# A change to a kernel

A Trainium2 kernel in raw Bass for eight cores. Each change is traced through the code before it is run; then its result is given, and at the end why.

## The inputs

From the reference program:

~~~python
kernel_name = 'mk_recurrent_d1_jaxref_4096_8803b8'
def setup_inputs(seed: int = 0):
    np.random.seed(seed)
    _w = jnp.asarray
    def _L0_attn_setup():
        import jax, jax.numpy as jnp
        import numpy as np
        EMBED = 4096
        H = 32
        KV = 8
        D = EMBED // H
        REP = H // KV
        def _rope(t, cos, sin):
            t = t.reshape(*t.shape[:-1], 2, D // 2)
            t1, t2 = (t[..., 0, :], t[..., 1, :])
            return jnp.concatenate([t1 * cos - t2 * sin, t1 * sin + t2 * cos], axis=-1)
        key = jax.random.key(seed)
        ks = jax.random.split(key, 7)
        B, S = (1, 2048)
        x = jax.random.normal(ks[0], (B, S, EMBED), dtype=jnp.float32)
        wq = jax.random.normal(ks[1], (EMBED, EMBED), dtype=jnp.float32) * 0.02
        bq = jax.random.normal(ks[2], (EMBED,), dtype=jnp.float32) * 0.02
        wk = jax.random.normal(ks[3], (EMBED, KV * D), dtype=jnp.float32) * 0.02
        bk = jax.random.normal(ks[4], (KV * D,), dtype=jnp.float32) * 0.02
        wv = jax.random.normal(ks[5], (EMBED, KV * D), dtype=jnp.float32) * 0.02
        bv = jax.random.normal(ks[6], (KV * D,), dtype=jnp.float32) * 0.02
        return {'x': x, 'wq': wq, 'bq': bq, 'wk': wk, 'bk': bk, 'wv': wv, 'bv': bv}
    _L0_attn_in = _L0_attn_setup()
    def _L0_ffn_setup():
        import jax, jax.numpy as jnp
        import numpy as np
        def sparsemax(z):
            E = z.shape[-1]
            z_sorted = -jnp.sort(-z, axis=-1)
            z_cum = jnp.cumsum(z_sorted, axis=-1)
            k = jnp.arange(1, E + 1, dtype=z.dtype)
            support = 1.0 + k * z_sorted > z_cum
            k_z = jnp.sum(support, axis=-1, keepdims=True)
            tau_sum = jnp.take_along_axis(z_cum, k_z.astype(jnp.int32) - 1, axis=-1)
            tau = (tau_sum - 1.0) / k_z.astype(z.dtype)
            return jnp.maximum(z - tau, 0.0)
        key = jax.random.key(seed)
        ks = jax.random.split(key, 6)
        B, S, D_IN, D_OUT, E, R = (8, 2048, 4096, 4096, 8, 16)
        x = jax.random.normal(ks[0], (B, S, D_IN), dtype=jnp.float32)
        W_base = jax.random.normal(ks[1], (D_OUT, D_IN), dtype=jnp.float32) * D_IN ** (-0.5)
        b_base = jax.random.normal(ks[2], (D_OUT,), dtype=jnp.float32) * 0.01
        W_router = jax.random.normal(ks[3], (E, D_IN), dtype=jnp.float32) * D_IN ** (-0.5)
        b_router = jnp.zeros((E,), dtype=jnp.float32)
        lora_A = jax.random.normal(ks[4], (E, D_IN, R), dtype=jnp.float32) * D_IN ** (-0.5)
        lora_B = jnp.zeros((E, R, D_OUT), dtype=jnp.float32)
        return {'x': x, 'W_base': W_base, 'b_base': b_base, 'W_router': W_router, 'b_router': b_router, 'lora_A': lora_A, 'lora_B': lora_B}
    _L0_ffn_in = _L0_ffn_setup()
    _d = {
        "L0_attn_x": _L0_attn_in["x"],
        "L0_attn_wq": _L0_attn_in["wq"],
        "L0_attn_bq": _L0_attn_in["bq"],
        "L0_attn_wk": _L0_attn_in["wk"],
        "L0_attn_bk": _L0_attn_in["bk"],
        "L0_attn_wv": _L0_attn_in["wv"],
        "L0_attn_bv": _L0_attn_in["bv"],
        "L0_ffn_W_base": _L0_ffn_in["W_base"],
        "L0_ffn_b_base": _L0_ffn_in["b_base"],
        "L0_ffn_W_router": _L0_ffn_in["W_router"],
        "L0_ffn_b_router": _L0_ffn_in["b_router"],
        "L0_ffn_lora_A": _L0_ffn_in["lora_A"],
        "L0_ffn_lora_B": _L0_ffn_in["lora_B"],
    }
    _x0 = _d["L0_attn_x"]
    _d["L0_attn_x"] = jax.random.normal(jax.random.fold_in(jax.random.key(seed), 1), (4, 2048, 4096), dtype=_x0.dtype)
    del _x0
    return _d
~~~

## The kernel

This version passes the check below.

~~~python
import numpy as np
from contextlib import ExitStack
import concourse.bass as bass
import concourse.mybir as mybir
from concourse.bass_utils import run_bass_kernel_spmd
F32 = mybir.dt.float32
BF16 = mybir.dt.bfloat16
AF = mybir.ActivationFunctionType
ALU = mybir.AluOpType
AX = mybir.AxisListType.X
DM = 4096
SEQ = 2048
NH = 16
NKV = 4
NT = 16
RSC = 0.08838834764831843
GUARD = (1.02 * RSC) ** 2
PRO = 64
FILLS = [("K", 0, b) for b in range(4)] + [("Q", 0, b) for b in range(4)]
for _h in range(NH):
    FILLS += [("G", _h, b) for b in range(4)]
    if _h % 4 == 1 and _h // 4 < 3:
        FILLS += [("K", _h // 4 + 1, b) for b in range(4)]
    if _h < NH - 1:
        FILLS += [("Q", _h + 1, b) for b in range(4)]
NMM = {"K": 32, "Q": 32, "G": 33}
COST = {"K": 1, "Q": 1, "G": 1}
def plan():
    steps = [[] for _ in range(PRO + 64 * NH)]
    done = [0] * len(FILLS)
    def spread(which, at):
        total = sum(NMM[FILLS[f][0]] * COST[FILLS[f][0]] for f in which)
        spent, k, j = 0, 0, 0
        for i, st in enumerate(at):
            while k < len(which) and spent * len(at) < total * (i + 1):
                f = which[k]
                kind = FILLS[f][0]
                need = (total * (i + 1) - spent * len(at) + COST[kind] * len(at) - 1) // (COST[kind] * len(at))
                n = min(NMM[kind] - j, max(1, need))
                steps[st].append((f, j, j + n))
                spent += n * COST[kind]
                j += n
                if j == NMM[kind]:
                    done[f] = st
                    k, j = k + 1, 0
    spread(list(range(8)), list(range(PRO)))
    f0 = 8
    for h in range(NH):
        n = 4 + (4 if h % 4 == 1 and h // 4 < 3 else 0) + (4 if h < NH - 1 else 0)
        base = PRO + 64 * h
        if h < NH - 1:
            spread(list(range(f0, f0 + n)), list(range(base, base + 64)))
        else:
            for b in range(4):
                spread([f0 + b], list(range(base + (0, 10, 24, 38)[b], base + (10, 24, 38, 52)[b])))
        f0 += n
    return steps, done
STEPS, DONE = plan()
ROPES = [f for f in range(len(FILLS)) if FILLS[f][0] != "G"]
GATES = [f for f in range(len(FILLS)) if FILLS[f][0] == "G"]
ROPE_OF = {f: i for i, f in enumerate(ROPES)}
GATE_OF = {(FILLS[f][1], FILLS[f][2]): i for i, f in enumerate(GATES)}
ROPE_Q = {(FILLS[f][1], FILLS[f][2]): i for i, f in enumerate(ROPES) if FILLS[f][0] == "Q"}
def at_step(fills, later, first=0):
    out = {}
    for i, f in enumerate(fills):
        out.setdefault(DONE[f] + later + (first if DONE[f] < PRO else 0), []).append(i)
    return out
ROPE_EV, ROPE_DO, ROPE_SQ = at_step(ROPES, 1), at_step(ROPES, 2), at_step(ROPES, 5)
ROPE_PT, ROPE_NM, ROPE_MX = at_step(ROPES, 6), at_step(ROPES, 8, 4), at_step(ROPES, 9, 4)
GATE_U, GATE_T, GATE_Y = at_step(GATES, 1), at_step(GATES, 3), at_step(GATES, 4)
LAST = PRO + 64 * NH + 10
BLOCKS = [FILLS[f][:2] for f in range(0, len(FILLS), 4)]
NB = len(BLOCKS)
BLOCK_AT = {}
for _w in range(2, NB):
    BLOCK_AT.setdefault(DONE[4 * (_w - 2) + 3] + 1, []).append(_w)
def av_steps(n):
    i = n % 16
    if n == 64 * NH:
        return [n - 3, n - 2, n - 1]
    if i == 0:
        return [n - 3, n - 2, n - 1] if n else []
    return [n - 3] if i >= 3 else []
def build_nc():
    nc = bass.Bass("TRN2", target_bir_lowering=False)
    xb = nc.dram_tensor("xb", [SEQ, DM], F32, kind="ExternalInput").ap()
    xr = nc.dram_tensor("xr", [64, 128, 512], F32, kind="ExternalInput").ap()
    wvp = nc.dram_tensor("wvp", [128, 32 * 512], F32, kind="ExternalInput").ap()
    law = nc.dram_tensor("law", [128, 32 * 136], F32, kind="ExternalInput").ap()
    wblk = nc.dram_tensor("wblk", [NB, 128, 33 * 128], F32, kind="ExternalInput").ap()
    bq2 = nc.dram_tensor("bq2", [128, NH], F32, kind="ExternalInput").ap()
    bk2 = nc.dram_tensor("bk2", [128, NKV], F32, kind="ExternalInput").ap()
    bb2 = nc.dram_tensor("bb2", [128, NH], F32, kind="ExternalInput").ap()
    bvr = nc.dram_tensor("bvr", [1, 512], F32, kind="ExternalInput").ap()
    brr = nc.dram_tensor("brr", [1, 8], F32, kind="ExternalInput").ap()
    cosf = nc.dram_tensor("cosf", [128, SEQ], F32, kind="ExternalInput").ap()
    ssin = nc.dram_tensor("ssin", [128, SEQ], F32, kind="ExternalInput").ap()
    i128 = nc.dram_tensor("i128", [128, 128], F32, kind="ExternalInput").ap()
    m32 = nc.dram_tensor("m32", [128, 128], F32, kind="ExternalInput").ap()
    out = nc.dram_tensor("out", [64, 128, 512], F32, kind="ExternalOutput").ap()
    es = ExitStack()
    SB = lambda n, sh, d: es.enter_context(nc.sbuf_tensor(n, sh, d))
    with es:
        xnt = SB("xnt", [128, 4 * 32 * 512], BF16)
        vt = SB("vt", [128, 16 * 4 * 130], BF16)
        ar = SB("ar", [128, 32000], BF16)
        c_id = SB("c_id", [128, 128], BF16)
        c_m32 = SB("c_m32", [128, 128], BF16)
        c_bq = SB("c_bq", [128, NH], F32)
        c_bk = SB("c_bk", [128, NKV], F32)
        c_bb = SB("c_bb", [128, NH], F32)
        c_br = SB("c_br", [128, 8], F32)
        c_eps = SB("c_eps", [128, 1], F32)
        c_scr = SB("c_scr", [128, 1], F32)
        kmx = SB("kmx", [128, 4], F32)
        part = SB("part", [128, 32], BF16)
        nmx = SB("nmx", [128, 2], F32)
        kmax2 = SB("kmax2", [128, 2], F32)
        qmx = SB("qmx", [128, 8], F32)
        bnd2 = SB("bnd2", [128, 8], F32)
        c_half = SB("c_half", [128, 1], F32)
        root = SB("root", [128, 8], F32)
        cneg = SB("cneg", [128, 8], F32)
        rz = SB("rz", [128, 4], F32)
        bank = [es.enter_context(nc.psum_tensor(f"pb{i}", [128, 512], F32)) for i in range(8)]
        xn4 = xnt[:].rearrange("p (tb fc c) -> p tb fc c", tb=4, c=512)
        vt4 = vt[:].rearrange("p (t k c) -> p t k c", t=16, c=130)
        def b16(o, n):
            return ar[:, o // 2:o // 2 + n]
        def f32(o, n):
            return ar[:, o // 2:o // 2 + 2 * n].bitcast(F32)
        wslot = [b16(0, 4224), b16(8448, 4224)]
        c_cos, c_sin = b16(16896, 2048), b16(20992, 2048)
        qch = [b16(25088 + 1024 * i, 512) for i in range(5)]
        qraw, qsw = b16(30208, 512), b16(31232, 512)
        exps = [b16(32256 + 1024 * i, 512) for i in range(4)]
        ych = [b16(36352 + 1024 * i, 512) for i in range(4)]
        turned, wide, wideT = b16(44544, 512), f32(45568, 32), f32(45696, 32)
        ubuf, tbuf, prod = f32(40448, 512), f32(42496, 512), f32(44544, 512)
        xo = [f32(46592, 512), f32(48640, 512)]
        yfeat = b16(50688, 512)
        hwT = b16(51712, 2048)
        kt = [b16(55808, 2048), b16(59904, 2048)]
        wv4 = b16(0, 16384).rearrange("p (k fc c) -> p k fc c", k=4, c=128)
        xs = [b16(32768, 4096), b16(40960, 4096), b16(51712, 4096)]
        bvrow = f32(49152, 512)
        law3 = b16(32768, 4352).rearrange("p (fc c) -> p fc c", c=136)
        bst = f32(60416, 48)
        mv = f32(60608, 2)
        sdv, rsd, nmr = f32(60616, 1), f32(60620, 1), f32(60624, 1)
        htok = b16(59904, 2048)
        zl, rv, mf = f32(41984, 128), f32(42496, 128), f32(43008, 128)
        tau, sr, cnt, rc = f32(43520, 16), f32(43584, 16), f32(43648, 16), f32(43712, 16)
        z3, rv3, mf3 = (a.rearrange("p (t c) -> p t c", c=8) for a in (zl, rv, mf))
        sem = lambda n: es.enter_context(nc.semaphore(n))
        s_cst, s_id, s_m32, s_law, s_cs = sem("s_cst"), sem("s_id"), sem("s_m32"), sem("s_law"), sem("s_cs")
        s_x = [sem("s_x0"), sem("s_x1"), sem("s_x2")]
        s_wv = [sem(f"s_wv{i}") for i in range(4)]
        s_w = [sem("s_w0"), sem("s_w1")]
        s_xl = [sem("s_xl0"), sem("s_xl1")]
        s_out = [sem("s_out0"), sem("s_out1")]
        s_yt = sem("s_yt")
        s_tr, s_v, s_lg, s_fill, s_s, s_av = sem("s_tr"), sem("s_v"), sem("s_lg"), sem("s_fill"), sem("s_s"), sem("s_av")
        s_prt = sem("s_prt")
        s_nrm, s_htr = sem("s_nrm"), sem("s_htr")
        s_fev = [sem("s_fev0"), sem("s_fev1")]
        s_sd, s_tev, s_exp, s_sq, s_t, s_hwT = sem("s_sd"), sem("s_tev"), sem("s_exp"), sem("s_sq"), sem("s_t"), sem("s_hwT")
        s_ini, s_var, s_xn, s_vadd, s_lev, s_hw = sem("s_ini"), sem("s_var"), sem("s_xn"), sem("s_vadd"), sem("s_lev"), sem("s_hw")
        s_rope, s_nmax, s_bq, s_y, s_avf, s_res = sem("s_rope"), sem("s_nmax"), sem("s_bq"), sem("s_y"), sem("s_avf"), sem("s_res")
        s_root, s_bnd = sem("s_root"), sem("s_bnd")
        block = es.enter_context(nc.Block())
        @block.gpsimd
        def _(e):
            def x_load(t):
                e.dma_start(out=xs[t % 3], in_=xb[128 * t:128 * t + 128, :]).then_inc(s_x[t % 3], 16)
            def wv_load(k):
                e.dma_start(out=wv4[:, k, :, :].rearrange("p fc c -> p (fc c)"),
                            in_=wvp[:, 4096 * k:4096 * k + 4096]).then_inc(s_wv[k], 16)
            x_load(0)
            e.dma_start(out=c_id[:], in_=i128).then_inc(s_id, 16)
            e.dma_start(out=c_m32[:], in_=m32).then_inc(s_m32, 16)
            x_load(1)
            wv_load(0)
            x_load(2)
            wv_load(1)
            for t in range(3, NT):
                e.wait_ge(s_tr, 4 * (t - 2))
                x_load(t)
                if t < 5:
                    wv_load(t - 1)
            e.wait_ge(s_tr, 4 * NT)
            e.dma_start(out=law3.rearrange("p fc c -> p (fc c)"), in_=law).then_inc(s_law, 16)
            e.wait_ge(s_v, NT)
            e.dma_start(out=wslot[0], in_=wblk[0]).then_inc(s_w[0], 16)
            e.dma_start(out=c_cos, in_=cosf).then_inc(s_cs, 16)
            e.dma_start(out=c_sin, in_=ssin).then_inc(s_cs, 16)
            e.dma_start(out=wslot[1], in_=wblk[1]).then_inc(s_w[1], 16)
            for st in range(LAST):
                for r in ROPE_MX.get(st, ()):
                    kind, h, b = FILLS[ROPES[r]]
                    if kind == "Q":
                        u = 4 * h + b
                        e.wait_ge(s_bq, u + 1)
                        e.tensor_tensor(root[:, u % 8:u % 8 + 1], bnd2[:, u % 8:u % 8 + 1], c_half[:],
                                        ALU.pow).then_inc(s_root, 1)
                        e.wait_ge(s_root, u + 1)
                        e.tensor_scalar(cneg[:, u % 8:u % 8 + 1], root[:, u % 8:u % 8 + 1], -1.0, None,
                                        ALU.mult).then_inc(s_bnd, 1)
                for w in BLOCK_AT.get(st, ()):
                    e.wait_ge(s_fill, 4 * (w - 2) + 4)
                    e.dma_start(out=wslot[w % 2], in_=wblk[w]).then_inc(s_w[w % 2], 16)
        @block.sync
        def _(e):
            e.dma_start(out=c_bq[:], in_=bq2).then_inc(s_cst, 16)
            e.dma_start(out=c_bk[:], in_=bk2).then_inc(s_cst, 16)
            e.dma_start(out=c_bb[:], in_=bb2).then_inc(s_cst, 16)
            e.dma_start(out=c_br[:], in_=brr.partition_broadcast(128)).then_inc(s_cst, 16)
            e.dma_start(out=bvrow, in_=bvr.partition_broadcast(128)).then_inc(s_cst, 16)
            e.wait_ge(s_vadd, NT)
            for u in range(2):
                e.dma_start(out=xo[u], in_=xr[u]).then_inc(s_xl[u], 16)
            for st in range(LAST):
                n = st - PRO
                for g in GATE_Y.get(st, ()):
                    e.wait_ge(s_y, g + 1)
                    if g >= 1:
                        e.wait_ge(s_yt, 16 * g)
                    if g >= 4:
                        e.wait_ge(s_avf, g - 3)
                    e.dma_start_transpose(out=ych[g % 4].rearrange("p (t c) -> p t c", c=128), in_=yfeat).then_inc(s_yt, 16)
                if n % 16 == 1 and 1 < n <= 64 * NH + 1:
                    u = n // 16 - 1
                    e.wait_ge(s_res, u + 1)
                    e.dma_start(out=out[u], in_=xo[u % 2]).then_inc(s_out[u % 2], 16)
                    if u + 2 < 64:
                        e.wait_ge(s_out[u % 2], 16 * (u // 2 + 1))
                        e.dma_start(out=xo[u % 2], in_=xr[u + 2]).then_inc(s_xl[u % 2], 16)
            e.wait_ge(s_out[0], 16 * 32)
            e.wait_ge(s_out[1], 16 * 32)
        @block.vector
        def _(e):
            e.memset(vt4[:, :, :, 128:130], 2.0)
            e.memset(c_half[:], 0.5)
            e.memset(c_eps[:], 1e-5).then_inc(s_ini, 1)
            def vadd(t):
                e.wait_ge(s_v, t + 1)
                if t == 0:
                    e.wait_ge(s_cst, 80)
                e.tensor_tensor(vt4[:, t, :, 0:128], bank[4 + t % 4][:].rearrange("p (k c) -> p k c", c=128),
                                bvrow.rearrange("p (k c) -> p k c", c=128), ALU.add).then_inc(s_vadd, 1)
            for t in range(NT):
                x = xs[t % 3]
                e.wait_ge(s_x[t % 3], 16 * (t // 3 + 1))
                for i in range(8):
                    e.bn_stats(bst[:, 6 * i:6 * i + 6], x[:, 512 * i:512 * i + 512])
                e.drain()
                e.bn_aggr(mv, bst).then_inc(s_var, 1)
                e.wait_ge(s_sd, t + 1)
                e.reciprocal(rsd, sdv)
                e.drain()
                e.tensor_scalar(nmr, mv[:, 0:1], rsd, -1.0, ALU.mult, ALU.mult)
                e.drain()
                e.tensor_scalar(x, x, rsd, nmr, ALU.mult, ALU.add).then_inc(s_xn, 1)
                if t == 4:
                    vadd(0)
                if t == 5:
                    vadd(1)
                    vadd(2)
                if t >= 5:
                    vadd(t - 2)
            vadd(NT - 2)
            vadd(NT - 1)
            for t in range(NT):
                e.wait_ge(s_lg, t + 1)
                e.tensor_tensor(z3[:, t, :], bank[t % 2][:, 128:136], c_br[:], ALU.add)
                e.tensor_copy(htok[:, 128 * t:128 * t + 128], bank[t % 2][:, 0:128]).then_inc(s_lev, 1)
            tau_b = tau.unsqueeze(2).to_broadcast([128, 16, 8])
            def sparse_first():
                e.drain()
                e.reduce_sum(tau, z3, axis=AX)
                e.drain()
                e.tensor_scalar(tau, tau, -1.0, 0.125, ALU.add, ALU.mult)
            def sparse_turn():
                e.drain()
                e.tensor_tensor(rv3, z3, tau_b, ALU.subtract)
                e.drain()
                e.tensor_scalar(rv, rv, 0.0, None, ALU.max)
                e.drain()
                e.tensor_scalar(mf, rv, 1e30, 1.0, ALU.mult, ALU.min)
                e.reduce_sum(sr, rv3, axis=AX)
                e.drain()
                e.reduce_sum(cnt, mf3, axis=AX)
                e.drain()
                e.reciprocal(rc, cnt)
                e.drain()
                e.scalar_tensor_tensor(out=sr, in0=sr, scalar=-1.0, in1=rc, op0=ALU.add, op1=ALU.mult)
                e.drain()
                e.tensor_tensor(tau, tau, sr, ALU.add)
            def sparse_end():
                e.drain()
                e.tensor_tensor(rv3, z3, tau_b, ALU.subtract)
                e.drain()
                e.tensor_scalar(rv, rv, 0.0, None, ALU.max)
                e.drain()
                h3 = htok.rearrange("p (g c) -> p g c", c=16)
                e.tensor_tensor(h3, h3, rv.unsqueeze(2).to_broadcast([128, 128, 16]), ALU.mult).then_inc(s_hw, 1)
            def finish(u):
                h, b = u // 4, u % 4
                e.wait_ge(s_av, 16 * (u + 1))
                e.wait_ge(s_yt, 16 * (GATE_OF[(h, b)] + 1))
                e.wait_ge(s_xl[u % 2], 16 * (u // 2 + 1))
                for k in range(2):
                    zc = bank[3 + k][:].rearrange("p (i c) -> p i c", c=256)[:, :, 128]
                    e.reciprocal(rz[:, 2 * k:2 * k + 2], zc)
                e.drain()
                if u >= 1:
                    e.wait_ge(s_res, u)
                for i in range(4):
                    mm = e.scalar_tensor_tensor(out=prod[:, 128 * i:128 * i + 128],
                                                in0=bank[3 + i // 2][:, 256 * (i % 2):256 * (i % 2) + 128],
                                                scalar=rz[:, i:i + 1], in1=ych[b][:, 128 * i:128 * i + 128],
                                                op0=ALU.mult, op1=ALU.mult)
                mm.then_inc(s_avf, 1)
                e.drain()
                e.tensor_tensor(xo[u % 2], prod, xo[u % 2], ALU.add).then_inc(s_res, 1)
            def rope(r):
                f = ROPES[r]
                kind, h, b = FILLS[f]
                e.wait_ge(s_fev[f % 2], f // 2 + 1)
                if r == 0:
                    e.wait_ge(s_cs, 32)
                if r >= 1:
                    e.wait_ge(s_prt, r)
                e.tensor_copy(qsw[0:64, :], qraw[64:128, :])
                e.tensor_copy(qsw[64:128, :], qraw[0:64, :])
                e.drain()
                e.tensor_tensor(qraw, qraw, c_cos[:, 512 * b:512 * b + 512], ALU.mult)
                e.tensor_tensor(qsw, qsw, c_sin[:, 512 * b:512 * b + 512], ALU.mult)
                e.drain()
                if kind == "Q":
                    c = 4 * h + b
                    if c >= 5:
                        e.wait_ge(s_s, 16 * (c - 4))
                    dst = qch[c % 5]
                else:
                    if h >= 2:
                        e.wait_ge(s_s, 256 * (h - 1))
                    dst = kt[h % 2][:, 512 * b:512 * b + 512]
                e.tensor_tensor(dst, qraw, qsw, ALU.add).then_inc(s_rope, 1)
            def norm_part(r, ends):
                e.wait_ge(s_sq, r + 1)
                if ends:
                    e.wait_ge(s_res, ends)
                if r >= 1:
                    e.wait_ge(s_prt, r)
                if r >= 2:
                    e.wait_ge(s_nrm, r - 1)
                e.transpose(turned, qsw)
                e.drain()
                with nc.allow_low_precision(reason="quarter sums of the squares in the norm bound, as the squares"):
                    e.reduce_sum(part[:, 16 * (r % 2):16 * (r % 2) + 16], turned.rearrange("p (b j) -> p b j", j=32),
                                 axis=AX).then_inc(s_prt, 1)
            def norm_max(r, ends):
                kind, h, b = FILLS[ROPES[r]]
                e.wait_ge(s_nrm, r + 1)
                if ends:
                    e.wait_ge(s_res, ends)
                e.reduce_max(nmx[:, r % 2:r % 2 + 1], bank[7][:, 0:16], axis=AX).then_inc(s_nmax, 1)
                e.drain()
                e.tensor_copy(wide, nmx[:, r % 2:r % 2 + 1].to_broadcast([128, 32]))
                e.drain()
                e.transpose(wideT, wide)
                e.drain()
                if kind == "K":
                    e.reduce_max(kmx[:, b:b + 1], wideT, axis=AX)
                    if b == 3:
                        e.drain()
                        e.reduce_max(kmax2[:, h % 2:h % 2 + 1], kmx[:], axis=AX)
                else:
                    u = 4 * h + b
                    e.reduce_max(qmx[:, u % 8:u % 8 + 1], wideT, axis=AX)
                    e.drain()
                    e.tensor_scalar(bnd2[:, u % 8:u % 8 + 1], qmx[:, u % 8:u % 8 + 1], kmax2[:, h // 4 % 2:h // 4 % 2 + 1], GUARD,
                                    ALU.mult, ALU.mult).then_inc(s_bq, 1)
            def gate_u(g):
                f = GATES[g]
                h = FILLS[f][1]
                e.wait_ge(s_fill, f + 1)
                if g >= 1:
                    e.wait_ge(s_y, g)
                e.tensor_scalar(ubuf, bank[5 + f % 2][:], c_bb[:, h:h + 1], None, ALU.add).then_inc(s_fev[f % 2], 1)
            def gate_y(g):
                e.wait_ge(s_t, g + 1)
                if g >= 1:
                    e.wait_ge(s_yt, 16 * g)
                e.scalar_tensor_tensor(out=yfeat, in0=tbuf, scalar=1.0, in1=ubuf,
                                       op0=ALU.add, op1=ALU.mult).then_inc(s_y, 1)
            for st in range(LAST):
                n = st - PRO
                if n % 16 == 1 and 1 < n <= 64 * NH + 1:
                    finish(n // 16 - 1)
                if st == 0:
                    sparse_first()
                if st in range(2, 42, 5):
                    sparse_turn()
                if st == 44:
                    sparse_end()
                for g in GATE_U.get(st, ()):
                    gate_u(g)
                for g in GATE_Y.get(st, ()):
                    gate_y(g)
                for r in ROPE_DO.get(st, ()):
                    rope(r)
                ends = min(max((n - 1) // 16, 0), 64)
                for r in ROPE_PT.get(st, ()):
                    norm_part(r, ends)
                for r in ROPE_MX.get(st, ()):
                    norm_max(r, ends)
        @block.scalar
        def _(e):
            e.wait_ge(s_ini, 1)
            e.activation(c_scr[:], c_eps[:], AF.Sqrt, bias=c_eps[:], scale=1.0)
            for t in range(NT):
                e.wait_ge(s_var, t + 1)
                e.activation(sdv, mv[:, 1:2], AF.Sqrt, bias=c_eps[:], scale=1.0).then_inc(s_sd, 1)
                tb, c0 = t // 4, 128 * (t % 4)
                for i in range(4):
                    e.wait_ge(s_tr, t * 4 + i + 1)
                    e.copy(xn4[:, tb, 8 * i:8 * i + 8, c0:c0 + 128],
                           bank[i][:].bitcast(BF16).rearrange("p (fc c) -> p fc c", c=128)).then_inc(s_tev, 1)
            for st in range(LAST):
                n = st - PRO
                if 0 <= n < 64 * NH:
                    u = n // 16
                    if n % 16 == 0:
                        e.wait_ge(s_bnd, u + 1)
                    e.wait_ge(s_s, n + 1)
                    if n >= 4:
                        e.wait_ge(s_av, n - 3)
                    e.activation(exps[n % 4], bank[n % 3][:], AF.Exp, bias=cneg[:, u % 8:u % 8 + 1],
                                 scale=RSC).then_inc(s_exp, 1)
                for r in ROPE_EV.get(st, ()):
                    f = ROPES[r]
                    kind, h, b = FILLS[f]
                    e.wait_ge(s_fill, f + 1)
                    if r == 0:
                        e.wait_ge(s_cst, 80)
                    else:
                        e.wait_ge(s_rope, r)
                    e.activation(qraw, bank[5 + f % 2][:], AF.Identity,
                                 bias=(c_bq if kind == "Q" else c_bk)[:, h:h + 1], scale=1.0).then_inc(s_fev[f % 2], 1)
                for g in GATE_T.get(st, ()):
                    f = GATES[g]
                    e.wait_ge(s_fev[f % 2], f // 2 + 1)
                    if g >= 1:
                        e.wait_ge(s_y, g)
                    e.activation(tbuf, ubuf, AF.Tanh, bias=0.0, scale=0.5).then_inc(s_t, 1)
                for r in ROPE_SQ.get(st, ()):
                    kind, h, b = FILLS[ROPES[r]]
                    e.wait_ge(s_rope, r + 1)
                    src = qch[(4 * h + b) % 5] if kind == "Q" else kt[h % 2][:, 512 * b:512 * b + 512]
                    e.activation(qsw, src, AF.Square, bias=0.0, scale=1.0).then_inc(s_sq, 1)
                if st == 50:
                    for k in range(2):
                        e.wait_ge(s_htr, k + 1)
                        e.copy(hwT[:, 1024 * k:1024 * k + 1024], bank[3 + k][:].bitcast(BF16)).then_inc(s_hwT, 1)
        @block.tensor
        def _(e):
            def tile_of(t):
                return xn4[:, t // 4, :, 128 * (t % 4):128 * (t % 4) + 128]
            def turn(t):
                if t == 0:
                    e.wait_ge(s_id, 16)
                e.wait_ge(s_xn, t + 1)
                for i in range(4):
                    if t >= 1:
                        e.wait_ge(s_tev, 4 * (t - 1) + i + 1)
                    pt = bank[i][:].bitcast(BF16)
                    for j in range(8):
                        fc = 8 * i + j
                        mm = e.transpose(pt[:, 128 * j:128 * j + 128], xs[t % 3][:, 128 * fc:128 * fc + 128], c_id[:])
                    mm.then_inc(s_tr, 1)
            def value(t, k, n):
                e.wait_ge(s_tev, 4 * t + 4)
                e.wait_ge(s_wv[k + n - 1], 16)
                if t >= 4:
                    e.wait_ge(s_vadd, t - 3)
                for fc in range(32):
                    mm = e.matmul(bank[4 + t % 4][:, 128 * k:128 * (k + n)], tile_of(t)[:, fc, :],
                                  wv4[:, k:k + n, fc, :], start=fc == 0, stop=fc == 31)
                if k + n == 4:
                    mm.then_inc(s_v, 1)
            turn(0)
            value(0, 0, 1)
            turn(1)
            value(1, 0, 1)
            value(0, 1, 1)
            turn(2)
            value(1, 1, 1)
            value(2, 0, 1)
            value(2, 1, 1)
            value(0, 2, 1)
            value(1, 2, 1)
            turn(3)
            value(2, 2, 1)
            value(3, 0, 1)
            value(3, 1, 1)
            value(3, 2, 1)
            value(0, 3, 1)
            turn(4)
            value(1, 3, 1)
            value(2, 3, 1)
            value(3, 3, 1)
            for t in range(4, NT):
                if t + 1 < NT:
                    turn(t + 1)
                value(t, 0, 4)
            e.wait_ge(s_law, 16)
            for t in range(NT):
                if t >= 2:
                    e.wait_ge(s_lev, t - 1)
                else:
                    e.wait_ge(s_tev, 4 * NT)
                for fc in range(32):
                    mm = e.matmul(bank[t % 2][:, 0:136], tile_of(t)[:, fc, :], law3[:, fc, :], start=fc == 0, stop=fc == 31)
                mm.then_inc(s_lg, 1)
            def fill(f, j0, j1):
                kind, h, b = FILLS[f]
                w = f // 4
                ps = bank[5 + f % 2]
                wt = wslot[w % 2]
                if j0 == 0:
                    if f % 4 == 0:
                        e.wait_ge(s_w[w % 2], 16 * (w // 2 + 1))
                    if f == 0:
                        e.wait_ge(s_vadd, NT)
                    elif f == 1:
                        e.wait_ge(s_vadd, NT)
                    else:
                        e.wait_ge(s_fev[f % 2], f // 2)
                for j in range(j0, j1):
                    if kind == "G":
                        if f == GATES[0] and j == 32:
                            e.wait_ge(s_hwT, 2)
                        mm = e.matmul(ps[:], wt[:, 128 * j:128 * j + 128],
                                      xn4[:, b, j, :] if j < 32 else hwT[:, 512 * b:512 * b + 512],
                                      start=j == 0, stop=j == 32)
                    else:
                        mm = e.matmul(ps[:], wt[:, 128 * j:128 * j + 128], xn4[:, b, j, :], start=j == 0, stop=j == 31)
                if j1 == NMM[kind]:
                    mm.then_inc(s_fill, 1)
            def values(m):
                u, i = m // 16, m % 16
                e.wait_ge(s_exp, m + 1)
                if m == 0:
                    e.wait_ge(s_hwT, 2)
                elif i == 0:
                    e.wait_ge(s_avf, u)
                for k in range(4):
                    mm = e.matmul(bank[3 + k // 2][:, 256 * (k % 2):256 * (k % 2) + 129],
                                  exps[m % 4][:, 128 * k:128 * k + 128], vt4[:, i, u // 16, 0:129],
                                  start=i == 0 and k % 2 == 0, stop=i == 15, skip_group_check=True)
                mm.then_inc(s_av, 1)
            for st in range(PRO + 64 * NH + 1):
                n = st - PRO
                if 0 <= n < 64 * NH:
                    u, i = n // 16, n % 16
                    h, b = u // 4, u % 4
                    if i == 0:
                        e.wait_ge(s_rope, ROPE_Q[(h, b)] + 1)
                    if n < 3:
                        e.wait_ge(s_lev, NT)
                    else:
                        e.wait_ge(s_exp, n - 2)
                    e.matmul(bank[n % 3][:], kt[h // 4 % 2][:, 128 * i:128 * i + 128], qch[u % 5],
                             start=True, stop=True).then_inc(s_s, 1)
                if st < PRO + 64 * NH:
                    for f, j0, j1 in STEPS[st]:
                        fill(f, j0, j1)
                for r in ROPE_NM.get(st, ()):
                    e.wait_ge(s_prt, r + 1)
                    if r >= 1:
                        e.wait_ge(s_nmax, r)
                    else:
                        e.wait_ge(s_m32, 16)
                        e.wait_ge(s_lev, NT)
                    e.matmul(bank[7][:, 0:16], c_m32[:], part[:, 16 * (r % 2):16 * (r % 2) + 16],
                             start=True, stop=True).then_inc(s_nrm, 1)
                if st == 48:
                    e.wait_ge(s_hw, 1)
                    for t in range(NT):
                        mm = e.transpose(bank[3 + t // 8][:].bitcast(BF16)[:, 128 * (t % 8):128 * (t % 8) + 128],
                                         htok[:, 128 * t:128 * t + 128], c_id[:])
                        if t % 8 == 7:
                            mm.then_inc(s_htr, 1)
                if n >= 0:
                    for m in av_steps(n):
                        values(m)
    return nc
def _host_consts():
    inv = 10000.0 ** (-(np.arange(0, 128, 2, dtype=np.float64) / 128.0))
    t = np.arange(SEQ, dtype=np.float64)
    ang = inv[:, None] * t[None, :]
    cos = np.cos(ang)
    sin = np.sin(ang)
    return dict(cosf=np.concatenate([cos, cos], 0).astype(np.float32),
                ssin=np.concatenate([-sin, sin], 0).astype(np.float32),
                m32=np.tile(np.eye(32, dtype=np.float32), (4, 4)),
                i128=np.eye(128, dtype=np.float32))
def _cols(m):
    return np.ascontiguousarray(m.reshape(32, 128, -1).transpose(1, 0, 2).reshape(128, -1))
_NC = None
def kernel(L0_attn_x, L0_attn_wq, L0_attn_bq, L0_attn_wk, L0_attn_bk, L0_attn_wv,
           L0_attn_bv, L0_ffn_W_base, L0_ffn_b_base, L0_ffn_W_router, L0_ffn_b_router,
           L0_ffn_lora_A, L0_ffn_lora_B):
    global _NC
    if _NC is None:
        _NC = build_nc()
    nc = _NC
    x = np.ascontiguousarray(np.asarray(L0_attn_x, dtype=np.float32))
    wq, bq = np.asarray(L0_attn_wq, np.float32), np.asarray(L0_attn_bq, np.float32)
    wk, bk = np.asarray(L0_attn_wk, np.float32), np.asarray(L0_attn_bk, np.float32)
    wv, bv = np.asarray(L0_attn_wv, np.float32), np.asarray(L0_attn_bv, np.float32)
    wb, bb = np.asarray(L0_ffn_W_base, np.float32).T, np.asarray(L0_ffn_b_base, np.float32)
    la = np.asarray(L0_ffn_lora_A, np.float32).transpose(1, 0, 2).reshape(DM, 128)
    lb = np.asarray(L0_ffn_lora_B, np.float32).reshape(128, DM)
    wr = np.asarray(L0_ffn_W_router, np.float32).T
    C = _host_consts()
    C["law"] = _cols(np.concatenate([la, wr], 1))
    C["brr"] = np.ascontiguousarray(np.asarray(L0_ffn_b_router, np.float32).reshape(1, 8))
    halves = []
    for p in range(2):
        m = dict(C)
        wblk = np.zeros((NB, 128, 33 * 128), np.float32)
        for i, (kind, h) in enumerate(BLOCKS):
            if kind == "K":
                c0 = (p * NKV + h) * 128
                wblk[i, :, :4096] = _cols(wk[:, c0:c0 + 128])
            else:
                c0 = (p * NH + h) * 128
                wblk[i, :, :4096] = _cols((wq if kind == "Q" else wb)[:, c0:c0 + 128])
                if kind == "G":
                    wblk[i, :, 4096:] = lb[:, c0:c0 + 128]
        m["wblk"] = wblk
        m["wvp"] = np.concatenate([_cols(wv[:, c:c + 128]) for c in range(p * 512, p * 512 + 512, 128)], 1)
        m["bq2"] = np.ascontiguousarray(bq[p * 2048:p * 2048 + 2048].reshape(NH, 128).T)
        m["bk2"] = np.ascontiguousarray(bk[p * 512:p * 512 + 512].reshape(NKV, 128).T)
        m["bvr"] = np.ascontiguousarray(bv[p * 512:p * 512 + 512].reshape(1, 512))
        m["bb2"] = np.ascontiguousarray(bb[p * 2048:p * 2048 + 2048].reshape(NH, 128).T)
        halves.append(m)
    in_maps = []
    for c in range(8):
        m = dict(halves[c % 2])
        xc = x[c // 2]
        m["xb"] = xc
        xh = xc[:, (c % 2) * 2048:(c % 2) * 2048 + 2048].reshape(4, 4, 128, NH, 128)
        m["xr"] = np.ascontiguousarray(xh.transpose(3, 0, 2, 1, 4).reshape(64, 128, 512))
        in_maps.append(m)
    res = run_bass_kernel_spmd(nc, in_maps, core_ids=list(range(8)))
    outp = np.empty((4, SEQ, DM), dtype=np.float32)
    for c in range(8):
        o = res.results[c]["out"].reshape(NH, 4, 128, 4, 128).transpose(1, 3, 2, 0, 4)
        outp[c // 2, :, (c % 2) * 2048:(c % 2) * 2048 + 2048] = o.reshape(SEQ, 2048)
    return outp
~~~

## The check

Each version is built for the chip and then run in the instruction-level simulator with its race detector on. The run must end, and the outputs must be finite and agree with the reference within bounds. A version can fail by a data race, a semaphore race, a deadlock, NaN or inf, wrong values, a read of memory that it has not written, or a refusal by the build. The simulator fills memory that was never written with NaN and refuses most reads of bytes that still belong to an earlier tile.

## Change 1, to the kernel above

~~~diff
--- before.py
+++ after.py
@@ -13,6 +13,7 @@
 NH = 16
 NKV = 4
 NT = 16
+NPT = 5
 RSC = 0.08838834764831843
 GUARD = (1.02 * RSC) ** 2
 PRO = 64
@@ -135,13 +136,14 @@
         qch = [b16(25088 + 1024 * i, 512) for i in range(5)]
         qraw, qsw = b16(30208, 512), b16(31232, 512)
         exps = [b16(32256 + 1024 * i, 512) for i in range(4)]
-        ych = [b16(36352 + 1024 * i, 512) for i in range(4)]
+        yft = [b16(36352 + 1024 * i, 512) for i in range(3)]
+        yc = b16(39424, 512)
         turned, wide, wideT = b16(44544, 512), f32(45568, 32), f32(45696, 32)
         ubuf, tbuf, prod = f32(40448, 512), f32(42496, 512), f32(44544, 512)
         xo = [f32(46592, 512), f32(48640, 512)]
-        yfeat = b16(50688, 512)
         hwT = b16(51712, 2048)
         kt = [b16(55808, 2048), b16(59904, 2048)]
+        yps = bank[7][:, 256:512]
         wv4 = b16(0, 16384).rearrange("p (k fc c) -> p k fc c", k=4, c=128)
         xs = [b16(32768, 4096), b16(40960, 4096), b16(51712, 4096)]
         bvrow = f32(49152, 512)
@@ -149,6 +151,7 @@
         bst = f32(60416, 48)
         mv = f32(60608, 2)
         sdv, rsd, nmr = f32(60616, 1), f32(60620, 1), f32(60624, 1)
+        id32, m32f = f32(51200, 128), f32(61952, 128)
         htok = b16(59904, 2048)
         zl, rv, mf = f32(41984, 128), f32(42496, 128), f32(43008, 128)
         tau, sr, cnt, rc = f32(43520, 16), f32(43584, 16), f32(43648, 16), f32(43712, 16)
@@ -156,30 +159,34 @@
         sem = lambda n: es.enter_context(nc.semaphore(n))
         s_cst, s_id, s_m32, s_law, s_cs = sem("s_cst"), sem("s_id"), sem("s_m32"), sem("s_law"), sem("s_cs")
         s_x = [sem("s_x0"), sem("s_x1"), sem("s_x2")]
+        s_xp = [[sem(f"s_xp{t}_{q}") for q in range(4)] for t in range(NPT)]
         s_wv = [sem(f"s_wv{i}") for i in range(4)]
         s_w = [sem("s_w0"), sem("s_w1")]
         s_xl = [sem("s_xl0"), sem("s_xl1")]
         s_out = [sem("s_out0"), sem("s_out1")]
-        s_yt = sem("s_yt")
         s_tr, s_v, s_lg, s_fill, s_s, s_av = sem("s_tr"), sem("s_v"), sem("s_lg"), sem("s_fill"), sem("s_s"), sem("s_av")
-        s_prt = sem("s_prt")
+        s_prt, s_yt = sem("s_prt"), sem("s_yt")
         s_nrm, s_htr = sem("s_nrm"), sem("s_htr")
         s_fev = [sem("s_fev0"), sem("s_fev1")]
+        s_yc = sem("s_yc")
         s_sd, s_tev, s_exp, s_sq, s_t, s_hwT = sem("s_sd"), sem("s_tev"), sem("s_exp"), sem("s_sq"), sem("s_t"), sem("s_hwT")
-        s_ini, s_var, s_xn, s_vadd, s_lev, s_hw = sem("s_ini"), sem("s_var"), sem("s_xn"), sem("s_vadd"), sem("s_lev"), sem("s_hw")
+        s_ini, s_idc, s_mc, s_var, s_xn, s_vadd, s_lev, s_hw = sem("s_ini"), sem("s_idc"), sem("s_mc"), sem("s_var"), sem("s_xn"), sem("s_vadd"), sem("s_lev"), sem("s_hw")
         s_rope, s_nmax, s_bq, s_y, s_avf, s_res = sem("s_rope"), sem("s_nmax"), sem("s_bq"), sem("s_y"), sem("s_avf"), sem("s_res")
         s_root, s_bnd = sem("s_root"), sem("s_bnd")
         block = es.enter_context(nc.Block())
         @block.gpsimd
         def _(e):
             def x_load(t):
-                e.dma_start(out=xs[t % 3], in_=xb[128 * t:128 * t + 128, :]).then_inc(s_x[t % 3], 16)
+                if t < NPT:
+                    for q in range(4):
+                        e.dma_start(out=xs[t % 3][:, 1024 * q:1024 * q + 1024],
+                                    in_=xb[128 * t:128 * t + 128, 1024 * q:1024 * q + 1024]).then_inc(s_xp[t][q], 16)
+                else:
+                    e.dma_start(out=xs[t % 3], in_=xb[128 * t:128 * t + 128, :]).then_inc(s_x[t % 3], 16)
             def wv_load(k):
                 e.dma_start(out=wv4[:, k, :, :].rearrange("p fc c -> p (fc c)"),
                             in_=wvp[:, 4096 * k:4096 * k + 4096]).then_inc(s_wv[k], 16)
             x_load(0)
-            e.dma_start(out=c_id[:], in_=i128).then_inc(s_id, 16)
-            e.dma_start(out=c_m32[:], in_=m32).then_inc(s_m32, 16)
             x_load(1)
             wv_load(0)
             x_load(2)
@@ -212,6 +219,9 @@
                     e.dma_start(out=wslot[w % 2], in_=wblk[w]).then_inc(s_w[w % 2], 16)
         @block.sync
         def _(e):
+            e.dma_start(out=id32, in_=i128).then_inc(s_id, 16)
+            e.wait_ge(s_tr, 12)
+            e.dma_start(out=m32f, in_=m32).then_inc(s_m32, 16)
             e.dma_start(out=c_bq[:], in_=bq2).then_inc(s_cst, 16)
             e.dma_start(out=c_bk[:], in_=bk2).then_inc(s_cst, 16)
             e.dma_start(out=c_bb[:], in_=bb2).then_inc(s_cst, 16)
@@ -222,13 +232,6 @@
                 e.dma_start(out=xo[u], in_=xr[u]).then_inc(s_xl[u], 16)
             for st in range(LAST):
                 n = st - PRO
-                for g in GATE_Y.get(st, ()):
-                    e.wait_ge(s_y, g + 1)
-                    if g >= 1:
-                        e.wait_ge(s_yt, 16 * g)
-                    if g >= 4:
-                        e.wait_ge(s_avf, g - 3)
-                    e.dma_start_transpose(out=ych[g % 4].rearrange("p (t c) -> p t c", c=128), in_=yfeat).then_inc(s_yt, 16)
                 if n % 16 == 1 and 1 < n <= 64 * NH + 1:
                     u = n // 16 - 1
                     e.wait_ge(s_res, u + 1)
@@ -249,10 +252,15 @@
                     e.wait_ge(s_cst, 80)
                 e.tensor_tensor(vt4[:, t, :, 0:128], bank[4 + t % 4][:].rearrange("p (k c) -> p k c", c=128),
                                 bvrow.rearrange("p (k c) -> p k c", c=128), ALU.add).then_inc(s_vadd, 1)
+            e.wait_ge(s_id, 16)
+            e.tensor_copy(c_id[:], id32).then_inc(s_idc, 1)
             for t in range(NT):
                 x = xs[t % 3]
-                e.wait_ge(s_x[t % 3], 16 * (t // 3 + 1))
+                if t >= NPT:
+                    e.wait_ge(s_x[t % 3], 16 * (t // 3 - (NPT - 1 - t % 3) // 3))
                 for i in range(8):
+                    if t < NPT and i % 2 == 0:
+                        e.wait_ge(s_xp[t][i // 2], 16)
                     e.bn_stats(bst[:, 6 * i:6 * i + 6], x[:, 512 * i:512 * i + 512])
                 e.drain()
                 e.bn_aggr(mv, bst).then_inc(s_var, 1)
@@ -261,8 +269,11 @@
                 e.drain()
                 e.tensor_scalar(nmr, mv[:, 0:1], rsd, -1.0, ALU.mult, ALU.mult)
                 e.drain()
-                e.tensor_scalar(x, x, rsd, nmr, ALU.mult, ALU.add).then_inc(s_xn, 1)
+                e.tensor_scalar(x[:, :2048], x[:, :2048], rsd, nmr, ALU.mult, ALU.add).then_inc(s_xn, 1)
+                e.tensor_scalar(x[:, 2048:], x[:, 2048:], rsd, nmr, ALU.mult, ALU.add).then_inc(s_xn, 1)
                 if t == 4:
+                    e.wait_ge(s_m32, 16)
+                    e.tensor_copy(c_m32[:], m32f).then_inc(s_mc, 1)
                     vadd(0)
                 if t == 5:
                     vadd(1)
@@ -306,9 +317,8 @@
                 h3 = htok.rearrange("p (g c) -> p g c", c=16)
                 e.tensor_tensor(h3, h3, rv.unsqueeze(2).to_broadcast([128, 128, 16]), ALU.mult).then_inc(s_hw, 1)
             def finish(u):
-                h, b = u // 4, u % 4
                 e.wait_ge(s_av, 16 * (u + 1))
-                e.wait_ge(s_yt, 16 * (GATE_OF[(h, b)] + 1))
+                e.wait_ge(s_yc, u + 1)
                 e.wait_ge(s_xl[u % 2], 16 * (u // 2 + 1))
                 for k in range(2):
                     zc = bank[3 + k][:].rearrange("p (i c) -> p i c", c=256)[:, :, 128]
@@ -319,7 +329,7 @@
                 for i in range(4):
                     mm = e.scalar_tensor_tensor(out=prod[:, 128 * i:128 * i + 128],
                                                 in0=bank[3 + i // 2][:, 256 * (i % 2):256 * (i % 2) + 128],
-                                                scalar=rz[:, i:i + 1], in1=ych[b][:, 128 * i:128 * i + 128],
+                                                scalar=rz[:, i:i + 1], in1=yc[:, 128 * i:128 * i + 128],
                                                 op0=ALU.mult, op1=ALU.mult)
                 mm.then_inc(s_avf, 1)
                 e.drain()
@@ -392,9 +402,11 @@
                 e.tensor_scalar(ubuf, bank[5 + f % 2][:], c_bb[:, h:h + 1], None, ALU.add).then_inc(s_fev[f % 2], 1)
             def gate_y(g):
                 e.wait_ge(s_t, g + 1)
-                if g >= 1:
-                    e.wait_ge(s_yt, 16 * g)
-                e.scalar_tensor_tensor(out=yfeat, in0=tbuf, scalar=1.0, in1=ubuf,
+                if g >= 3:
+                    e.wait_ge(s_yt, g - 2)
+                half = lambda a: a.rearrange("p (two c) -> p two c", two=2)
+                e.scalar_tensor_tensor(out=yft[g % 3].rearrange("p (c two) -> p two c", two=2),
+                                       in0=half(tbuf), scalar=1.0, in1=half(ubuf),
                                        op0=ALU.add, op1=ALU.mult).then_inc(s_y, 1)
             for st in range(LAST):
                 n = st - PRO
@@ -427,8 +439,8 @@
                 tb, c0 = t // 4, 128 * (t % 4)
                 for i in range(4):
                     e.wait_ge(s_tr, t * 4 + i + 1)
-                    e.copy(xn4[:, tb, 8 * i:8 * i + 8, c0:c0 + 128],
-                           bank[i][:].bitcast(BF16).rearrange("p (fc c) -> p fc c", c=128)).then_inc(s_tev, 1)
+                    e.copy(xn4[:, tb, 8 * i:8 * i + 8, c0:c0 + 128].rearrange("p (g two) c -> p g two c", two=2),
+                           bank[i][:].bitcast(BF16).rearrange("p (g c two) -> p g two c", g=4, two=2)).then_inc(s_tev, 1)
             for st in range(LAST):
                 n = st - PRO
                 if 0 <= n < 64 * NH:
@@ -440,6 +452,13 @@
                         e.wait_ge(s_av, n - 3)
                     e.activation(exps[n % 4], bank[n % 3][:], AF.Exp, bias=cneg[:, u % 8:u % 8 + 1],
                                  scale=RSC).then_inc(s_exp, 1)
+                if n % 16 == 0 and 16 <= n <= 64 * NH:
+                    u = n // 16 - 1
+                    e.wait_ge(s_yt, u + 1)
+                    if u >= 1:
+                        e.wait_ge(s_avf, u)
+                    e.copy(yc.rearrange("p (two g c) -> p two g c", two=2, g=2),
+                           yps.bitcast(BF16).rearrange("p (g c two) -> p two g c", g=2, two=2)).then_inc(s_yc, 1)
                 for r in ROPE_EV.get(st, ()):
                     f = ROPES[r]
                     kind, h, b = FILLS[f]
@@ -472,43 +491,45 @@
             def turn(t):
                 if t == 0:
                     e.wait_ge(s_id, 16)
-                e.wait_ge(s_xn, t + 1)
                 for i in range(4):
+                    if i % 2 == 0:
+                        e.wait_ge(s_xn, 2 * t + i // 2 + 1)
                     if t >= 1:
                         e.wait_ge(s_tev, 4 * (t - 1) + i + 1)
-                    pt = bank[i][:].bitcast(BF16)
-                    for j in range(8):
-                        fc = 8 * i + j
-                        mm = e.transpose(pt[:, 128 * j:128 * j + 128], xs[t % 3][:, 128 * fc:128 * fc + 128], c_id[:])
+                    for j in range(4):
+                        g = 4 * i + j
+                        mm = e.transpose(bank[i][:, 128 * j:128 * j + 128],
+                                         xs[t % 3].bitcast(F32)[:, 128 * g:128 * g + 128], id32)
                     mm.then_inc(s_tr, 1)
             def value(t, k, n):
-                e.wait_ge(s_tev, 4 * t + 4)
                 e.wait_ge(s_wv[k + n - 1], 16)
                 if t >= 4:
                     e.wait_ge(s_vadd, t - 3)
                 for fc in range(32):
+                    if fc % 8 == 0:
+                        e.wait_ge(s_tev, 4 * t + fc // 8 + 1)
                     mm = e.matmul(bank[4 + t % 4][:, 128 * k:128 * (k + n)], tile_of(t)[:, fc, :],
                                   wv4[:, k:k + n, fc, :], start=fc == 0, stop=fc == 31)
                 if k + n == 4:
                     mm.then_inc(s_v, 1)
             turn(0)
+            turn(1)
             value(0, 0, 1)
-            turn(1)
             value(1, 0, 1)
+            turn(2)
+            value(2, 0, 1)
             value(0, 1, 1)
-            turn(2)
             value(1, 1, 1)
-            value(2, 0, 1)
             value(2, 1, 1)
+            turn(3)
+            value(3, 0, 1)
+            value(3, 1, 1)
             value(0, 2, 1)
             value(1, 2, 1)
-            turn(3)
             value(2, 2, 1)
-            value(3, 0, 1)
-            value(3, 1, 1)
             value(3, 2, 1)
+            turn(4)
             value(0, 3, 1)
-            turn(4)
             value(1, 3, 1)
             value(2, 3, 1)
             value(3, 3, 1)
@@ -583,17 +604,27 @@
                     if r >= 1:
                         e.wait_ge(s_nmax, r)
                     else:
-                        e.wait_ge(s_m32, 16)
+                        e.wait_ge(s_mc, 1)
                         e.wait_ge(s_lev, NT)
                     e.matmul(bank[7][:, 0:16], c_m32[:], part[:, 16 * (r % 2):16 * (r % 2) + 16],
                              start=True, stop=True).then_inc(s_nrm, 1)
                 if st == 48:
                     e.wait_ge(s_hw, 1)
+                    e.wait_ge(s_idc, 1)
                     for t in range(NT):
                         mm = e.transpose(bank[3 + t // 8][:].bitcast(BF16)[:, 128 * (t % 8):128 * (t % 8) + 128],
                                          htok[:, 128 * t:128 * t + 128], c_id[:])
                         if t % 8 == 7:
                             mm.then_inc(s_htr, 1)
+                if n >= 0 and n % 16 == 15:
+                    u = n // 16
+                    e.wait_ge(s_y, GATE_OF[(u // 4, u % 4)] + 1)
+                    if u >= 1:
+                        e.wait_ge(s_yc, u)
+                    for g in range(2):
+                        mm = e.transpose(yps[:, 128 * g:128 * g + 128],
+                                         yft[u % 3].bitcast(F32)[:, 128 * g:128 * g + 128], id32)
+                    mm.then_inc(s_yt, 1)
                 if n >= 0:
                     for m in av_steps(n):
                         values(m)
@@ -609,7 +640,7 @@
                 m32=np.tile(np.eye(32, dtype=np.float32), (4, 4)),
                 i128=np.eye(128, dtype=np.float32))
 def _cols(m):
-    return np.ascontiguousarray(m.reshape(32, 128, -1).transpose(1, 0, 2).reshape(128, -1))
+    return np.ascontiguousarray(m.reshape(16, 128, 2, -1).transpose(1, 0, 2, 3).reshape(128, -1))
 _NC = None
 def kernel(L0_attn_x, L0_attn_wq, L0_attn_bq, L0_attn_wk, L0_attn_bk, L0_attn_wv,
            L0_attn_bv, L0_ffn_W_base, L0_ffn_b_base, L0_ffn_W_router, L0_ffn_b_router,
~~~

### Trace

1. Hunks in order.
- `NPT = 5`.
- `ych`, `yfeat` give way to `yft` (three, bytes 36352–39424), `yc` (39424–40448), `yps = bank[7][:, 256:512]`.
- `id32` (51200–51712) and `m32f` (61952–62464) are added.
- Semaphores `s_xp`, `s_yc`, `s_idc`, `s_mc` are added; `s_yt` now counts by 1.
- GpSimd: quarter loads for tiles 0–4; the two constant loads leave.
- Sync: loads `id32` and `m32f`; the transposing DMAs leave.
- Vector: copies to `c_id`, `c_m32`; split normalisation; `finish` reads `yc`; `gate_y` writes interleaved pairs.
- Scalar: permuted evacuation; a new copy `yps` to `yc`.
- Tensor: fp32 pair transposes, finer `value` waits, new order, transposes into `yps` at `n % 16 == 15`.
- Host: `_cols` pairs rows.

2. Do the new bytes overlap live ones? `bvrow` ends at 51200, and `xs[2]` and `hwT` start at 51712, so `id32` is alone. `xo[1]` ends at 50688. `m32f` lies inside `htok` and `kt[1]` (59904–64000), but `tensor_copy(c_m32[:], m32f)` runs at tile 4, and Vector writes `htok` only after tile 15. `bst`, `mv`, `nmr` end at 60628. `yc` ends where `ubuf` starts. `yft` and `yc` lie under `xs[0]` and `law3`, both finished before the first `gate_y`, since Vector has by then waited for `s_lg` 16. No overlap remains.

3. Are the load counts right? For t = 5 the wait is 16·(1 − (4−2)//3) = 16 on `s_x[2]`, whose first increment is now tile 5. For t = 6 it is 16·(2 − 1) = 16 on `s_x[0]`, and for t = 7 it is 16 on `s_x[1]`. For t = 15 it is 16·(5 − 1) = 64, after tiles 6, 9, 12 and 15. Every quarter has its own semaphore. The counts agree.

4. Does the pair layout agree? `xs.bitcast(F32)` column 128g+p holds features 256g+2p and 256g+2p+1. The evacuation `"p (g c two) -> p g two c"` puts them at fc = 2g+two, partition p. The host's `reshape(16, 128, 2, -1).transpose(1, 0, 2, 3)` puts row 256g+2p+two at the same place. The Trainium skill's PSUM page says transposes write the input dtype uncast and that bf16 PSUM reads need only 2-byte alignment, so the strided reads are legal. An fp32 NaN pattern would need an all-ones exponent in the odd element, which finite normalised data does not have.

5. Does `yc` come out right? `gate_y` places token two·256+c at pair c. The transpose of group g gives partition p the token two·256+128g+p. The copy stores it at 128·(2·two+g)+feature, which `finish` reads as block i = 2·two+g. Values agree.

6. Can the startup order lock? `turn(1)` needs `s_xn` 3, hence `s_sd` 2, which Scalar gives after evacuating tile 0, and `turn(0)` feeds that. `x_load(3)` needs `s_tr` 4 and `x_load(4)` needs 8; both turns precede any value that needs `wv` 2 or 3. `m32f` needs `s_tr` 12, from `turn(2)`, which needs only `wv` 0 first. `vadd(0)` needs `value(0,3,1)`, issued before `turn(5)`. No cycle appears.

7. Are the `yft`/`yc` handoffs ordered? `gate_y(3)` waits for `s_yt` 1, given at n = 15, while its own step is n = 36. The transpose for u waits for `s_y` u+1 and `s_yc` u; the copy waits for `s_yt` u+1 and `s_avf` u; `finish(u)` waits for `s_yc` u+1. In the last head G is done at local 9, 23, 37, 51, and `gate_y` runs at 13, 27, 41, 55, before 15, 31, 47, 63. The buffers themselves are protected.

8. `yps` shares bank 7 with the norm matmul's `bank[7][:, 0:16]`. Are TensorE, VectorE and ScalarE kept apart there? The PSUM page says that two engines on one bank and quadrant collide even at disjoint columns, so disjoint columns do not separate them.

First find the norm steps. A plain head spreads 260 matmuls over 64 steps, 4.0625 a step. The Q fills end at totals 164, 196, 228, 260, so at local steps 40, 48, 55, 63. `ROPE_NM` is 8 later: 48, 56, 63 and 7 of the next head. `ROPE_MX` is one step after each.

9. Take the third Q fill of head 0's window, norm matmul at local 63, n = 63. TensorE issues `e.matmul(bank[7][:, 0:16], ...).then_inc(s_nrm, 1)`. In the same step, since 63 % 16 = 15 and u = 3, it waits for `s_y` 4 (gate 3, done at 32, `gate_y` at 36) and `s_yc` 3 (copy at n = 48), then issues `e.transpose(yps[...])` twice. Neither wait follows this norm's maximum.

VectorE, at n = 64, waits for `s_nrm` r+1 and `s_res` ends, with ends = 63//16 = 3, the finish of u = 2. Then it runs `e.reduce_max(nmx..., bank[7][:, 0:16])`. Nothing waits for `s_yt` 4. The norm matmul's increment releases VectorE's read just as TensorE's next instructions write the same bank in all four quadrants. Could `s_nmax` order them? Only the next norm matmul waits on it, not the transposes. The pair is unordered in both directions.

10. Is an earlier pair open too? Prologue norm r = 7 has its matmul at step 63+12 = 75 and its maximum at step 76 (n = 12). The u = 0 transposes at n = 15 wait for `s_y` 1, which `gate_y(0)` gives at step 75, ahead of that maximum on VectorE. `s_exp` leads back to the bound of u = 0 but not to this maximum. So this pair is also unordered, though usually some steps apart.

11. ScalarE against TensorE: the copy for u = 2 runs at n = 48 after `s_yt` 3. The norm matmul of the first Q fill is also at n = 48 and waits only for `s_prt` and `s_nmax`, never for `s_yc`. TensorE may write bank 7 while ScalarE reads it. At n = 64 the copy for u = 3 and the maximum of step 9 can also both read bank 7, which the same page counts as a collision.

12. Weighing: layout, space, counts and startup hold. Bank 7 is shared by three engines with semaphores that protect the columns but not the bank. The unordered pairs begin with u = 0 and become near-simultaneous at n = 48 and 63. The remaining doubt is whether the detector judges disjoint columns of one bank; the rule for the chip counts them. The forecast is a data race by PSUM bank conflict on bank 7.

Verdict before the run: it fails with a data race (chance of passing: 17 in 100).

### Result

The version failed with a data race.

~~~text
PsumBankConflict: PSUM bank conflict (core 0): PE WRITE(pb7) and the earlier DVE READ(pb7) both use PSUM bank 7, partitions 0-31, and nothing orders them: the earlier instruction is DVE instruction #421 and engine PE is only synchronized with DVE instructions through #420.
Prior Instruction I-1401 : DVE TensorReduce out=[dt.float32@nmx_set+1:[[2, 128], [1, 1]]] in=[dt.float32@pb7_set:[[512, 128], [1, 16]]] op=AluOpType.max axis=AxisListType.X  update:S[s_nmax]++1
Current Instruction I-11093 :  PE Matmult out=[dt.float32@pb7_set+256:[[512, 128], [1, 128]]] in=[dt.float32@ar_set+12800:[[16000, 128], [1, 128]], dt.float32@ar_set+9088:[[16000, 128], [1, 128]]] start_tensor_calc=True stop_tensor_calc=True is_transpose=True tile_size=(128, 128) tile_position=(0, 0) 
~~~

## Trying a fix

Step 10 found it. The PE WRITE at `pb7_set+256` reads `ar_set+9088`, byte 36352, `yft[0]`; the DVE READ is a maximum into `nmx_set+1`, an odd r, as r = 7 is. `s_y` 1 reaches only #420; #421 stays open. Steps 9 and 11 name other pairs, mended too.

~~~diff
--- before.py
+++ after.py
@@ -607,4 +607,6 @@
                         e.wait_ge(s_mc, 1)
                         e.wait_ge(s_lev, NT)
+                    if n >= 16:
+                        e.wait_ge(s_yc, n // 16)
                     e.matmul(bank[7][:, 0:16], c_m32[:], part[:, 16 * (r % 2):16 * (r % 2) + 16],
                              start=True, stop=True).then_inc(s_nrm, 1)
@@ -622,4 +624,5 @@
                     if u >= 1:
                         e.wait_ge(s_yc, u)
+                    e.wait_ge(s_nmax, sum(len(rs) for at, rs in ROPE_NM.items() if at <= st))
                     for g in range(2):
                         mm = e.transpose(yps[:, 128 * g:128 * g + 128],
~~~

Each transpose pair now follows every maximum of the norm matmuls issued before it, and each norm matmul follows every copy of `yps`, so bank 7 has one user at a time. The new risk is deadlock. At n = 63 the awaited maximum is VectorE's at n = 64, ahead of `finish(3)`; at n = 48 the awaited copy needs only `s_av` 45, already issued. No cycle shows. A fault hidden behind the first message remains possible. Chance of passing: 86 in 100.

The patched version passed the check.

The run confirms that the waits on `s_nmax` and `s_yc` order bank 7 without deadlock in the simulator; the patched version was not run on a chip. Neither wait was tested alone. This cures the fault and gives up the overlap of bank 7's two uses. The forecast's "needs only `s_av` 45" is false: the copy also waits for `s_yt` 3 and `s_avf` 2, and the exponential before it for `s_bnd` 4 and `s_s` 49.

## Why change 1 failed

The deciding rule, collision per bank and 32-partition quadrant whatever the columns, is in the Trainium skill's PSUM page. In the kernel before change 1, once the startup's value sums had left it, bank 7 held only norms, ordered by `s_nrm` and `s_nmax`. On a chip, accesses that overlap in time would raise `PSUM_COLLISION`, and the reader could get wrong data; no such run was made.

The trace in hindsight. Step 8 decided it: one bank, three engines, and disjoint columns do not separate them. Step 9 developed the pair of u = 3, whose norm is r = 10 and would write `nmx` column 0. The message shows column 1, so it fits step 10's pair, which the trace gave second. The counts there (75, 76, n = 15) recompute correctly.

Step 12's doubt about disjoint columns is settled: the detector reported two accesses at disjoint columns, and its message names only the bank and partitions 0-31. The pairs of steps 9 and 11 were not reported; the patched version orders them through `s_nmax` and `s_yc`. Its pass also supports steps 2 to 7 on layout, counts and startup order in the simulator.

To carry over. When a change moves a second use into free columns of a PSUM bank, check that each engine's access to that bank is ordered with the other use's reads and writes by other engines in the same 32-partition quadrants, including a reader whose completion semaphore only its old partner waits on.
